# A change to a kernel

A Trainium2 kernel in Tile. Each change is traced through the code before it is run; then its result is given, and at the end why.

## The kernel

This version passes the check below. Parts that the changes do not touch are left out, as marked.

~~~python
import math
from contextlib import ExitStack
import concourse.bass as bass
import concourse.tile as tile
from concourse import mybir
from concourse.masks import make_causal_mask, make_identity
from concourse._compat import with_exitstack
F32 = mybir.dt.float32
BF16 = mybir.dt.bfloat16
F32R = mybir.dt.float32r
AF = mybir.ActivationFunctionType
ALU = mybir.AluOpType
AX = mybir.AxisListType
PSUM = bass.MemoryType.PSUM
P = 128
GT = 4
EPS_LN = 1e-5
@with_exitstack
def two_layer_sandwich(
    ctx: ExitStack,
    tc: tile.TileContext,
    x,
# ... lines 23 to 38 left out
):
    nc = tc.nc
    B, T, D = x.shape
    NT = B * T // P
    NG = NT // GT
    TB = T // P
    DC = D // P
    GW = GT * P
    H0 = f0_w1.shape[1]
    HC = H0 // P
    FF = f1_wg.shape[1]
    NS = FF // (4 * P)
    xf = x.flatten_outer_dims().rearrange("(t p) d -> p t d", p=P)
    of = out.flatten_outer_dims().rearrange("(t p) d -> p t d", p=P)
    keep = ctx.enter_context(tc.tile_pool(name="keep", bufs=1))
    ps_stack = ExitStack()
    ps = ps_stack.enter_context(tc.tile_pool(name="ps", bufs=2, space=PSUM))
    def ps_a(name):
        return ps.tile([P, 1024], F32, tag="a", name=name)
    def ps_t(name):
        return ps.tile([P, 512], F32, tag="t", name=name)
    def ps_o(name):
        return ps.tile([P, 512], F32, tag="o", name=name)
    ident = keep.tile([P, P], F32, tag="ident", name="ident")
    make_identity(nc, ident)
    cmask = keep.tile([P, P], F32, tag="cmask", name="cmask")
    make_causal_mask(nc, cmask, mask_val=-3.0e38)
    ones = keep.tile([P, P], F32, tag="ones", name="ones")
    nc.gpsimd.memset(ones, 1.0)
    eps_t = keep.tile([P, 1], F32, tag="eps", name="eps_t")
    nc.gpsimd.memset(eps_t, EPS_LN)
    x_sb = keep.tile([P, NT, D], F32, tag="x", name="x_sb")
    aw_stack, l0_stack = ExitStack(), ExitStack()
    aw = aw_stack.enter_context(tc.tile_pool(name="aw", bufs=1, side="right"))
    w0 = l0_stack.enter_context(tc.tile_pool(name="w0", bufs=1))
    s0 = l0_stack.enter_context(tc.tile_pool(name="s0", bufs=2))
    for t in range(GT):
        nc.sync.dma_start(out=x_sb[:, t, :], in_=xf[:, t, :])
    wq0 = w0.tile([P, DC, D], F32, tag="wq0", name="wq0")
    nc.scalar.dma_start(out=wq0, in_=a0_wq.rearrange("(c p) f -> p c f", p=P))
    wkv0 = w0.tile([P, DC, P], F32, tag="wkv0", name="wkv0")
    nc.scalar.dma_start(out=wkv0, in_=a0_wkv.rearrange("(c p) f -> p c f", p=P))
    bq0 = w0.tile([P, D], F32, tag="bq0", name="bq0")
    nc.scalar.dma_start(out=bq0, in_=a0_bq.partition_broadcast(P))
    bkv0 = w0.tile([P, P], F32, tag="bkv0", name="bkv0")
    nc.scalar.dma_start(out=bkv0, in_=a0_bkv.partition_broadcast(P))
    w1 = w0.tile([P, DC, H0], F32, tag="w1", name="w1")
    w2 = w0.tile([P, DC, H0], F32, tag="w2", name="w2")
    w3 = w0.tile([P, HC, D], F32, tag="w3", name="w3")
    w3f = w3.rearrange("p c d -> p (c d)")
    for wt, src in ((w1, f0_w1), (w2, f0_w2)):
        s = src.rearrange("(c p) f -> p c f", p=P)
        for c in range(DC):
            nc.sync.dma_start(out=wt[:, c, :], in_=s[:, c, :])
    for g in range(1, NG):
        for t in range(GT * g, GT * g + GT):
            nc.sync.dma_start(out=x_sb[:, t, :], in_=xf[:, t, :])
        if g == 1:
            nc.sync.dma_start(out=w3, in_=f0_w3.rearrange("(c p) d -> p c d", p=P))
    wq1 = aw.tile([P, DC, D], F32, tag="wq1", name="wq1")
    wkv1 = aw.tile([P, DC, 256], F32, tag="wkv1", name="wkv1")
    cos_t = aw.tile([P, TB, 32], F32, tag="cos", name="cos_t")
    sin_t = aw.tile([P, TB, 32], F32, tag="sin", name="sin_t")
    nc.sync.dma_start(out=wq1, in_=a1_wq.rearrange("(c p) f -> p c f", p=P))
    nc.sync.dma_start(out=wkv1, in_=a1_wkv.rearrange("(c p) f -> p c f", p=P))
    nc.sync.dma_start(out=cos_t, in_=rope_cos.rearrange("(t p) f -> p t f", p=P))
    nc.sync.dma_start(out=sin_t, in_=rope_sin.rearrange("(t p) f -> p t f", p=P))
    def ln_stats(pool, srcs, name):
        n = len(srcs)
        st = pool.tile([P, n, 6], F32, tag=f"st{n}", name=f"st_{name}")
        mv = pool.tile([P, n, 2], F32, tag=f"mv{n}", name=f"mv_{name}", bufs=4)
        rs = pool.tile([P, n], F32, tag=f"rs{n}", name=f"rs_{name}", bufs=4)
        for k, s in enumerate(srcs):
            nc.vector.bn_stats(out=st[:, k, :], in_=s)
            nc.vector.bn_aggr(out=mv[:, k, :], in_=st[:, k, :])
        nc.scalar.activation(rs, mv[:, :, 1], AF.Sqrt, bias=eps_t)
        nc.vector.reciprocal(rs, rs)
        return mv, rs
    def ln_apply(dst, src, mv, rs, k):
        nc.vector.tensor_scalar(
            dst, src, mv[:, k, 0:1], rs[:, k : k + 1], ALU.subtract, ALU.mult
        )
    def transpose4(src, name):
        pt = ps_t(f"pt_{name}")
        for c in range(4):
            nc.tensor.transpose(pt[:, c * P : (c + 1) * P], src[:, c * P : (c + 1) * P], ident)
        return pt
    def ln_group_T(pool, g, dst, name):
        tiles = [x_sb[:, GT * g + k, :] for k in range(GT)]
        mv, rs = ln_stats(pool, tiles, name)
        for k in range(GT):
            xn = pool.tile([P, D], F32, tag="xn", name=f"xn_{name}_{k}")
            ln_apply(xn, tiles[k], mv, rs, k)
            pt = transpose4(xn, f"{name}_{k}")
            nc.scalar.copy(
                dst[:, :, k * P : (k + 1) * P], pt.rearrange("p (c t) -> p c t", c=DC)
            )
    def ln_residual(pool, src, t, name):
        mv, rs = ln_stats(pool, [src], name)
        tmp = pool.tile([P, D], F32, tag="tmp", name=f"tmp_{name}")
        ln_apply(tmp, src, mv, rs, 0)
        nc.gpsimd.tensor_tensor(x_sb[:, t, :], x_sb[:, t, :], tmp, ALU.add)
    NGRP, HPG, HD = 4, 8, 16
    def l0_attn(g):
        tiles = [x_sb[:, GT * g + k, :] for k in range(GT)]
        mv, rs = ln_stats(s0, tiles, f"a0_{g}")
        aos = []
        for k in range(GT):
            nm = f"{g}_{k}"
            xn = s0.tile([P, D], F32, tag="xn", name=f"xna_{nm}")
            ln_apply(xn, tiles[k], mv, rs, k)
            pt = transpose4(xn, f"a0_{nm}")
            xT = s0.tile([P, DC, P], F32, tag="xT", name=f"xT_{nm}")
            nc.scalar.copy(xT.rearrange("p c t -> p (c t)"), pt)
            pa = ps_a(f"pqkv_{nm}")
            for c in range(DC):
                nc.tensor.matmul(
                    pa[:, :D], xT[:, c, :], wq0[:, c, :], start=(c == 0), stop=(c == DC - 1)
                )
            for c in range(DC):
                nc.tensor.matmul(
                    pa[:, D : D + P], xT[:, c, :], wkv0[:, c, :],
                    start=(c == 0), stop=(c == DC - 1),
                )
            q = s0.tile([P, NGRP, HPG, HD], F32, tag="q", name=f"q_{nm}")
            nc.vector.tensor_tensor(q.rearrange("p g h d -> p (g h d)"), pa[:, :D], bq0, ALU.add)
            kv = s0.tile([P, NGRP, 2, HD], F32, tag="kv", name=f"kv_{nm}")
            nc.vector.tensor_tensor(
                kv.rearrange("p g s d -> p (g s d)"), pa[:, D : D + P], bkv0, ALU.add
            )
            full = [P, NGRP, HPG, HD]
            nc.vector.tensor_tensor(
                q, q, kv[:, :, 0, :].unsqueeze(2).to_broadcast(full), ALU.mult
            )
            sc = s0.tile([P, NGRP * HPG, 1], F32, tag="sc", name=f"sc_{nm}")
            nc.vector.tensor_reduce(
                sc.rearrange("p h o -> p (h o)"), q.rearrange("p g h d -> p (g h) d"),
                AX.X, ALU.add,
            )
            mx = s0.tile([P, NGRP * HPG], F32, tag="mx", name=f"mx_{nm}")
            nc.vector.tensor_reduce(mx, sc, AX.X, ALU.max)
            at = s0.tile([P, NGRP * HPG, 1], F32, tag="at", name=f"at_{nm}")
            nc.vector.tensor_tensor(at, sc, mx.unsqueeze(2), ALU.subtract)
            nc.scalar.activation(at, at, AF.Exp, scale=1.0 / math.sqrt(HD))
            sm = s0.tile([P, NGRP * HPG], F32, tag="sm", name=f"sm_{nm}")
            nc.vector.tensor_reduce(sm, at, AX.X, ALU.add)
            nc.vector.reciprocal(sm, sm)
            nc.vector.tensor_tensor(at, at, sm.unsqueeze(2), ALU.mult)
            ao = s0.tile([P, NGRP, HPG, HD], F32, tag="ao", name=f"ao_{nm}", bufs=4)
            nc.vector.tensor_tensor(
                ao,
                at.rearrange("p (g h) o -> p g h o", g=NGRP).to_broadcast(full),
                kv[:, :, 1, :].unsqueeze(2).to_broadcast(full),
                ALU.mult,
            )
            aos.append(ao.rearrange("p g h d -> p (g h d)"))
        mv, rs = ln_stats(s0, aos, f"ao_{g}")
        for k in range(GT):
            ln_apply(aos[k], aos[k], mv, rs, k)
            nc.gpsimd.tensor_tensor(tiles[k], tiles[k], aos[k], ALU.add)
    def quantize(wf, name):
        n = wf.shape[1] // DC
        part = s0.tile([P, DC], F32, tag="part", name=f"part_{name}")
        for c in range(DC):
            junk = s0.tile([P, n], F32, tag="junk", name=f"junk_{name}_{c}", bufs=1)
            nc.scalar.activation(
                junk, wf[:, c * n : (c + 1) * n], AF.Abs, accum_out=part[:, c : c + 1]
            )
        pt = ps_o(f"psum_{name}")
        nc.tensor.matmul(pt[:, :DC], ones, part, start=True, stop=True)
        tot = s0.tile([P, 1], F32, tag="tot", name=f"tot_{name}")
        nc.vector.tensor_reduce(tot, pt[:, :DC], AX.X, ALU.add)
        th = s0.tile([P, 2], F32, tag="th", name=f"th_{name}")
        half = 0.5 / (P * DC * n)
        nc.vector.tensor_scalar(th[:, 0:1], tot, half, 0.5e-8, ALU.mult, ALU.add)
        nc.vector.tensor_scalar(th[:, 1:2], th[:, 0:1], -1.0, None, ALU.mult)
        for c in range(DC):
            w = wf[:, c * n : (c + 1) * n]
            neg = s0.tile([P, n], F32, tag="junk", name=f"neg_{name}_{c}", bufs=1)
            nc.vector.tensor_scalar(neg, w, th[:, 1:2], None, ALU.is_lt)
            nc.vector.scalar_tensor_tensor(w, w, th[:, 0:1], neg, ALU.is_gt, ALU.subtract)
    def l0_ffn_hidden(g, xT, chunks, hs):
        for hc in chunks:
            cols = slice(hc * P, (hc + 1) * P)
            pa = ps_a(f"ph0_{g}_{hc}")
            for half, wt in ((0, w1), (1, w2)):
                for c in range(DC):
                    nc.tensor.matmul(
                        pa[:, half * GW : (half + 1) * GW], wt[:, c, cols], xT[:, c, :],
                        start=(c == 0), stop=(c == DC - 1),
                    )
            sg = s0.tile([P, GW], F32, tag="sg", name=f"sg0_{g}_{hc}")
            nc.scalar.activation(sg, pa[:, :GW], AF.Sigmoid)
            h = s0.tile([P, GW], F32, tag="h", name=f"h0_{g}_{hc}", bufs=HC + 1)
            nc.vector.tensor_tensor(h, sg, pa[:, GW:], ALU.mult)
            hs.append(h)
    def l0_ffn_out(g, hs):
        for k in range(GT):
            po = ps_o(f"po0_{g}_{k}")
            for hc in range(HC):
                nc.tensor.matmul(
                    po, hs[hc][:, k * P : (k + 1) * P], w3[:, hc, :],
                    start=(hc == 0), stop=(hc == HC - 1),
                )
            ln_residual(s0, po, GT * g + k, f"f0_{g}_{k}")
    def l0_xT(g):
        xT = s0.tile([P, DC, GW], F32, tag="xTg", name=f"xTg_{g}", bufs=1)
        ln_group_T(s0, g, xT, f"f0_{g}")
        return xT
    l0_attn(0)
    quantize(w1.rearrange("p c f -> p (c f)"), "w1")
    quantize(w2.rearrange("p c f -> p (c f)"), "w2")
    xT = l0_xT(0)
    for g in range(NG):
        hs = []
        l0_ffn_hidden(g, xT, range(0, 5), hs)
        if g == 0:
            quantize(w3f, "w3")
        if g + 1 < NG:
            l0_attn(g + 1)
        l0_ffn_hidden(g, xT, range(5, HC), hs)
        if g + 1 < NG:
            xT = l0_xT(g + 1)
        l0_ffn_out(g, hs)
    l0_stack.close()
    ps_stack.close()
    at_stack = ExitStack()
    wc_pool = at_stack.enter_context(tc.tile_pool(name="wc", bufs=1))
    s1 = at_stack.enter_context(tc.tile_pool(name="s1", bufs=2))
    ps1 = at_stack.enter_context(tc.tile_pool(name="ps1", bufs=3, space=PSUM))
    wc1 = wc_pool.tile([P, DC, D], F32, tag="wc1", name="wc1")
    nc.sync.dma_start(out=wc1, in_=a1_wc.rearrange("(c p) f -> p c f", p=P))
    NH, NKV, DK = 16, 4, 32
    REP = NH // NKV
    QS = 1.0 / math.sqrt(DK)
    QK = D + NKV * DK
    NQ = T // GW
    def ring(name, dtype=F32, shape=(P, 1024)):
        return ps1.tile(list(shape), dtype, tag="a", name=name)
    identb = wc_pool.tile([P, P], BF16, tag="identb", name="identb")
    nc.vector.tensor_copy(identb, ident)
    cmaskb = wc_pool.tile([P, P], BF16, tag="cmaskb", name="cmaskb")
    nc.vector.tensor_copy(cmaskb, cmask)
    onesb = wc_pool.tile([P, P], BF16, tag="onesb", name="onesb")
    nc.gpsimd.memset(onesb, 1.0)
    blockb = wc_pool.tile([P, REP, DK], BF16, tag="blockb", name="blockb")
    nc.gpsimd.memset(blockb, 0.0)
    for r in range(REP):
        nc.gpsimd.memset(blockb[DK * r : DK * r + DK, r, :], 1.0)
    pms = []
    for k in range(3):
        pm = wc_pool.tile([P, GT, REP, DK], BF16, tag=f"pm{k}", name=f"pm{k}")
        nc.gpsimd.memset(pm, 0.0)
        pms.append(pm)
    n_pm = 0
    def in_pieces(m, name):
        nonlocal n_pm
        pm = pms[n_pm % 3]
        n_pm += 1
        r1 = s1.tile([P, GT, REP], F32, tag="r1", name=f"r1_{name}")
        nc.gpsimd.tensor_copy(pm[:, :, :, 0], m)
        nc.gpsimd.tensor_tensor(r1, m, pm[:, :, :, 0], ALU.subtract)
        nc.gpsimd.tensor_copy(pm[:, :, :, 1], r1)
        nc.gpsimd.tensor_tensor(pm[:, :, :, 2], r1, pm[:, :, :, 1], ALU.subtract)
        return pm
    def pieces_T(pm, name):
        pt = ring(f"pmt_{name}", BF16, (P, GT, P))
        for ii in range(GT):
            nc.tensor.transpose(pt[:, ii, :], pm[:, ii, :, :].rearrange("p r f -> p (r f)"), identb)
        mT = s1.tile([P, GW], BF16, tag="mT", name=f"mT_{name}", bufs=3)
        nc.scalar.copy(mT, pt.rearrange("p i t -> p (i t)"))
        return mT
    def transposed(src, pt, n=4):
        for c in range(n):
            nc.tensor.transpose(pt[:, c * P : (c + 1) * P], src[:, c * P : (c + 1) * P], ident)
# ... lines 314 to 317 left out
    def a1_start(b):
        st = Batch()
        st.b = b
        st.q, st.k, st.v = {}, {}, {}
        st.ln = [
            ln_stats(s1, [x_sb[:, b * TB + h * GT + k, :] for k in range(GT)], f"a1_{b}_{h}")
            for h in range(TB // GT)
        ]
        st.oT = {}
        return st
    def project_parts(st, i):
        nm = f"{st.b}_{i}"
        h = Task()
        G, ig = divmod(i, GT)
        cols = slice(ig * P, (ig + 1) * P)
        def first():
            if ig == 0:
                st.q[G] = [
                    s1.tile([P, REP, GW], F32R, tag="q4", name=f"q4_{nm}_{g}", bufs=7)
                    for g in range(NKV)
                ]
                st.k[G] = s1.tile([P, NKV, GW], F32R, tag="k4", name=f"k4_{nm}", bufs=3)
                st.v[G] = s1.tile([P, GT, NKV * DK], F32, tag="v", name=f"v_{nm}", bufs=3)
            mv, rs = st.ln[G]
            xn = s1.tile([P, D], F32, tag="xn", name=f"xn1_{nm}", bufs=1)
            ln_apply(xn, x_sb[:, st.b * TB + i, :], mv, rs, ig)
            pt = ring(f"pxt_{nm}")
            transposed(xn, pt)
            h.xT = s1.tile([P, DC, P], F32, tag="xT", name=f"xT1_{nm}", bufs=1)
            nc.scalar.copy(h.xT.rearrange("p c t -> p (c t)"), pt[:, :D])
        def second():
            pa = ring(f"pqkv1_{nm}")
            for c in range(DC):
                nc.tensor.matmul(
                    pa[:, :D], h.xT[:, c, :], wq1[:, c, :], start=(c == 0), stop=(c == DC - 1)
                )
            for c in range(DC):
                nc.tensor.matmul(
                    pa[:, D : D + 256], h.xT[:, c, :], wkv1[:, c, :],
                    start=(c == 0), stop=(c == DC - 1),
                )
            nc.scalar.copy(st.v[G][:, ig, :], pa[:, QK : QK + NKV * DK])
            nhk = QK // DK
            src = pa[:, :QK].rearrange("p (h f) -> p h f", f=DK)
            ra = s1.tile([P, nhk, DK], F32, tag="ra", name=f"ra_{nm}", bufs=1)
            nc.vector.tensor_tensor(
                ra, src, cos_t[:, i, :].unsqueeze(1).to_broadcast([P, nhk, DK]), ALU.mult
            )
            rb = s1.tile([P, nhk, DK], F32, tag="rb", name=f"rb_{nm}", bufs=1)
# ... lines 367 to 373 left out
            hk = s1.tile([P, NKV, 4, DK], F32R, tag="hl", name=f"hk_{nm}", bufs=3)
# ... lines 375 to 380 left out
        def q_halves(g):
            hq = s1.tile([P, REP, 2, 2, DK], F32R, tag="hl", name=f"hq_{nm}_{g}", bufs=3)
            qin = h.ra[:, g * REP : (g + 1) * REP, :]
            for s in range(2):
                nc.scalar.copy(hq[:, :, s, 0, :], qin)
            for s in range(2):
                nc.gpsimd.tensor_tensor(
                    hq[:, :, s, 1, :], qin, hq[:, :, s, 0, :].bitcast(F32), ALU.subtract
                )
            return hq.bitcast(F32).rearrange("p k s t f -> p (k s t f)")
        def third():
            pt = ring(f"pk4_{nm}")
            transposed(h.hk, pt)
            transposed(h.hq[0], pt[:, D:])
            h.hq += [q_halves(1), q_halves(2)]
            nc.scalar.copy(st.k[G][:, :, cols], pt[:, :D].rearrange("p (c t) -> p c t", c=NKV))
            nc.vector.tensor_copy(
                st.q[G][0][:, :, cols], pt[:, D:].rearrange("p (c t) -> p c t", c=REP)
            )
        def fourth():
            pt = ring(f"pq4_{nm}")
            transposed(h.hq[1], pt)
            transposed(h.hq[2], pt[:, D:])
            h.hq.append(q_halves(3))
            for u in range(2):
                src = pt[:, u * D : (u + 1) * D].rearrange("p (c t) -> p c t", c=REP)
                eng = nc.scalar.copy if u else nc.vector.tensor_copy
                eng(st.q[G][1 + u][:, :, cols], src)
        def fifth():
            pt = ring(f"pq5_{nm}")
            transposed(h.hq[3], pt)
            nc.vector.tensor_copy(
                st.q[G][3][:, :, cols], pt[:, :D].rearrange("p (c t) -> p c t", c=REP)
            )
        return [first, second, third, fourth, fifth]
    def two(pa, c0, c1):
        return pa.rearrange("p (e k) -> p e k", e=2)[:, :, c0:c1]
    def score_step(tk, ii, ch):
# ... lines 419 to 440 left out
    def maxima(tk):
        if tk.Q == 0:
            m = tk.mx[:, :, :, 0]
        else:
            m = s1.tile([P, GT, REP], F32, tag="mfin", name=f"mfin_{tk.nm}")
            nc.vector.tensor_reduce(m, tk.mx[:, :, :, : tk.Q + 1], AX.X, ALU.min)
        tk.pm = in_pieces(m, tk.nm)
    def maxima_T(tk):
        tk.mT = pieces_T(tk.pm, tk.nm)
    def prob_step(tk, j):
# ... lines 451 to 468 left out
        for pr in range(2):
            p = s1.tile([P, 2, GW], F32, tag="pT", name=f"pT_{tk.nm}_{j}_{pr}", bufs=6)
# ... lines 471 to 478 left out
    def value_step(tk, j):
# ... lines 480 to 482 left out
        if j == 0:
            tk.po = ps1.tile([P, 1024], F32, tag="o", name=f"po_{tk.nm}", bufs=1)
        for half, lhs in (
            (0, st.v[j // GT][:, j % GT, g * DK : (g + 1) * DK]), (GW, ones[:, :DK])
        ):
# ... lines 488 to 493 left out
        if j == last:
            tk.os = s1.tile([P, 2, GW], F32, tag="os", name=f"os_{tk.nm}", bufs=1)
            nc.scalar.copy(tk.os.rearrange("p s q -> p (s q)"), tk.po)
    def normalize_parts(tk):
        st = tk.st
        def first():
            pt = ring(f"psum_{tk.nm}")
            transposed(tk.os[:, 1, :], pt)
            rq = s1.tile([P, GT, REP], F32, tag="rq", name=f"rq_{tk.nm}")
            nc.vector.reciprocal(
                rq, pt[:, :GW].rearrange("p (i r f) -> p i r f", i=GT, r=REP)[:, :, :, 0]
            )
            tk.pr = in_pieces(rq, f"s{tk.nm}")
        def second():
            tk.rT = pieces_T(tk.pr, f"s{tk.nm}")
        def third():
            if tk.g == 0:
                st.oT[tk.Q] = s1.tile([P, NKV, GW], F32, tag="oT", name=f"oT_{tk.nm}", bufs=1)
            pb = ring(f"prb_{tk.nm}")
            nc.tensor.matmul(
                pb[:, :GW], blockb.rearrange("p r f -> p (r f)"), tk.rT, start=True, stop=True
            )
            nc.vector.tensor_tensor(st.oT[tk.Q][:, tk.g, :], tk.os[:, 0, :], pb[:, :GW], ALU.mult)
        return [first, second, third]
    def output_parts(st, Q):
        def part(i2):
            nm = f"{st.b}_{Q}_{i2}"
            py = ring(f"py_{nm}")
            for ii in (i2, i2 + 1):
                half = py[:, (ii - i2) * D : (ii - i2 + 1) * D]
                for c in range(DC):
                    nc.tensor.matmul(
                        half, st.oT[Q][:, c, ii * P : (ii + 1) * P], wc1[:, c, :],
                        start=(c == 0), stop=(c == DC - 1),
                    )
            ys = [py[:, k * D : (k + 1) * D] for k in range(2)]
            mv, rs = ln_stats(s1, ys, f"y_{nm}")
            for k in range(2):
                xt = x_sb[:, st.b * TB + GT * Q + i2 + k, :]
                tmp = s1.tile([P, D], F32, tag="tmp", name=f"tmpy_{nm}_{k}")
                ln_apply(tmp, ys[k], mv, rs, k)
                nc.gpsimd.tensor_tensor(xt, xt, tmp, ALU.add)
        return [lambda: part(0), lambda: part(2)]
    tasks = []
    for b in range(B):
        for Q in range(NQ):
            for g in range(NKV):
                tk = Task()
                tk.b, tk.Q, tk.g, tk.n, tk.nm = b, Q, g, len(tasks), f"{b}_{Q}_{g}"
                tk.pT = {}
                tasks.append(tk)
    batches = {}
    def batch(b):
        if b not in batches:
            batches[b] = a1_start(b)
        return batches[b]
    due = {}
    def later(step, parts, apart=1):
        for k, f in enumerate(parts):
            due.setdefault(step + k * apart, []).append(f)
    w1a = None
    wg, wu = {}, {}
    wgv = f1_wg.rearrange("(c p) f -> p c f", p=P)
    wuv = f1_wu.rearrange("(c p) f -> p c f", p=P)
    def load_gate_up(pool, S):
        cols = slice(S * 4 * P, (S + 1) * 4 * P)
        for d, src, n in ((wg, wgv, "wg"), (wu, wuv, "wu")):
            d[S] = pool.tile([P, DC, 4 * P], F32, tag=f"{n}{S}", name=f"{n}{S}")
            nc.sync.dma_start(out=d[S], in_=src[:, :, cols])
    with tc.manual_schedule(engines={mybir.EngineType.PE}):
# ... lines 564 to 571 left out
        LEAD = 2
        pos = 0
        def scores_up_to(n):
            nonlocal pos
            while pos < min(n, len(s_steps)):
                tk, ii, ch = s_steps[pos]
                if ii == 0 and ch == 0:
                    tk.st = batch(tk.b)
                    tk.mx = s1.tile([P, GT, REP, NQ], F32, tag="mxs", name=f"mxs_{tk.nm}", bufs=3)
                score_step(tk, ii, ch)
                pos += 1
                if pos == len(s_steps) or s_steps[pos][0] is not tk:
                    maxima(tk)
# ... lines 585 to 590 left out
        t0 = 0
# ... lines 592 to 604 left out
        def values(step):
            ptk, pj = prev.pop(0)
            value_step(ptk, pj)
            if pj == GT * ptk.Q + GT - 1:
                parts = normalize_parts(ptk)
                if ptk.g == NKV - 1:
                    parts = parts + output_parts(ptk.st, ptk.Q)
                later(step + 1, parts)
        for step, (tk, j) in enumerate(t_steps):
# ... lines 614 to 616 left out
            if nxt is not None:
# ... lines 618 to 620 left out
                scores_up_to(want)
                if before < s_end[nxt.n] <= pos:
                    later(step + 1, [lambda nxt=nxt: maxima_T(nxt)])
            if len(prev) > 1:
                values(step)
            prob_step(tk, j)
            prev.append((tk, j))
            if step == len(t_steps) - 3 * GT * NQ:
                aw_stack.close()
                w1a = ctx.enter_context(tc.tile_pool(name="w1a", bufs=1, side="right"))
                load_gate_up(w1a, 0)
        n = len(t_steps)
        while prev:
            values(n)
            n += 1
        while due:
            step = min(due)
            for f in due.pop(step):
                f()
    at_stack.close()
    ps = ctx.enter_context(tc.tile_pool(name="ps2", bufs=2, space=PSUM))
    w1b = ctx.enter_context(tc.tile_pool(name="w1b", bufs=1))
    s2 = ctx.enter_context(tc.tile_pool(name="s2", bufs=2))
    for S in range(1, NS):
        load_gate_up(w1b, S)
    wd = w1b.tile([P, NS * 4, D], F32, tag="wd", name="wd")
    wdv = f1_wd.rearrange("(f p) d -> p f d", p=P)
    for S in range(NS):
        nc.sync.dma_start(out=wd[:, 4 * S : 4 * S + 4, :], in_=wdv[:, 4 * S : 4 * S + 4, :])
    def f1_hidden(g, S, xT):
        nm = f"{g}_{S}"
        h = s2.tile([P, 4, GW], F32, tag=f"h{S}", name=f"h1_{nm}", bufs=1)
        ab = s2.tile([P, 4, GW], F32, tag="ab", name=f"ab_{nm}", bufs=1)
        for j in range(4):
            cols = slice(j * P, (j + 1) * P)
            pa = ps_a(f"ph1_{nm}_{j}")
            for half, wt in ((0, wg[S]), (1, wu[S])):
                for c in range(DC):
                    nc.tensor.matmul(
                        pa[:, half * GW : (half + 1) * GW], wt[:, c, cols], xT[:, c, :],
                        start=(c == 0), stop=(c == DC - 1),
                    )
            sg = s2.tile([P, GW], F32, tag="sg", name=f"sg1_{nm}_{j}")
            nc.scalar.activation(sg, pa[:, :GW], AF.Sigmoid)
            nc.vector.tensor_tensor(sg, sg, pa[:, :GW], ALU.mult)
            nc.vector.tensor_tensor(h[:, j, :], sg, pa[:, GW:], ALU.mult)
            nc.scalar.activation(ab[:, j, :], h[:, j, :], AF.Abs)
        g1 = s2.tile([P, 3, GW], BF16, tag="g1", name=f"g1_{nm}", bufs=1)
        g2 = s2.tile([P, 2, GW], BF16, tag="g2", name=f"g2_{nm}", bufs=1)
        g3 = s2.tile([P, GW], BF16, tag="g3", name=f"g3_{nm}", bufs=1)
# ... lines 671 to 673 left out
        sa = s2.tile([P, 2, GW], BF16, tag="sa", name=f"sa_{nm}", bufs=1)
        sb = s2.tile([P, 2, GW], BF16, tag="sb", name=f"sb_{nm}", bufs=1)
# ... lines 676 to 686 left out
        return h
    def f1_out(g, k, hs):
        t = GT * g + k
        po = ps_o(f"po1_{g}_{k}")
        for S in range(NS):
            for j in range(4):
                nc.tensor.matmul(
                    po, hs[S][:, j, k * P : (k + 1) * P], wd[:, 4 * S + j, :],
                    start=(S == 0 and j == 0), stop=(S == NS - 1 and j == 3),
                )
        ln_residual(s2, po, t, f"f1_{g}_{k}")
        nc.sync.dma_start(out=of[:, t, :], in_=x_sb[:, t, :])
    def f1_xT(g):
        xT = s2.tile([P, DC, GW], F32, tag="xTg", name=f"xTg1_{g}", bufs=1)
        ln_group_T(s2, g, xT, f"f1_{g}")
        return xT
    xT = f1_xT(0)
    for g in range(NG):
        hs = [f1_hidden(g, S, xT) for S in range(NS)]
# ... lines 706 to 713 left out
):
# ... lines 715 to 717 left out
    def lay(a):
        return np.ascontiguousarray(a)
    def hidden_columns(w):
        w = np.asarray(w)
        d, f = w.shape
        return lay(w.reshape(d, f // 512, 128, 4).transpose(0, 1, 3, 2).reshape(d, f))
# ... lines 724 to 727 left out
    cos, sin = np.cos(ang), np.sin(ang)
# ... lines 729 to 748 left out
    for name, a in ins.items():
        arrays[f"in_{name}"] = a
        args.append(
            nc.dram_tensor(f"in_{name}", a.shape, mybir.dt.from_np(a.dtype), kind="ExternalInput").ap()
        )
    shape = tuple(np.shape(L0_attn_x))
    args.append(nc.dram_tensor("out", shape, F32, kind="ExternalOutput").ap())
# ... lines 756 to 760 left out
~~~

## The check

Each version is built for the chip and then run in the instruction-level simulator with its race detector on. The run must end, and the outputs must be finite and agree with the reference within bounds. A version can fail by a data race, a semaphore race, a deadlock, NaN or inf, wrong values, a read of memory that it has not written, or a refusal by the build. The simulator fills memory that was never written with NaN and refuses most reads of bytes that still belong to an earlier tile. Tile gives a tile its slot at its first write; tiles of one tag take their slots in the order in which the code first writes them, while other ready work may be reordered; a deadlock over slots is found when the kernel is built.

## Change 1, to the kernel above

~~~diff
--- before.py
+++ after.py
@@ -58,7 +58,7 @@
     def ps_t(name):
         return ps.tile([P, 512], F32, tag="t", name=name)
     def ps_o(name):
-        return ps.tile([P, 512], F32, tag="o", name=name)
+        return ps.tile([P, 512], F32, tag="o", name=name, bufs=4)
     ident = keep.tile([P, P], F32, tag="ident", name="ident")
     make_identity(nc, ident)
     cmask = keep.tile([P, P], F32, tag="cmask", name="cmask")
@@ -68,41 +68,41 @@
     eps_t = keep.tile([P, 1], F32, tag="eps", name="eps_t")
     nc.gpsimd.memset(eps_t, EPS_LN)
     x_sb = keep.tile([P, NT, D], F32, tag="x", name="x_sb")
-    aw_stack, l0_stack = ExitStack(), ExitStack()
-    aw = aw_stack.enter_context(tc.tile_pool(name="aw", bufs=1, side="right"))
+    aw_stack, l0_stack, p0_stack = ExitStack(), ExitStack(), ExitStack()
+    p0 = p0_stack.enter_context(tc.tile_pool(name="p0", bufs=1, side="right"))
     w0 = l0_stack.enter_context(tc.tile_pool(name="w0", bufs=1))
     s0 = l0_stack.enter_context(tc.tile_pool(name="s0", bufs=2))
-    for t in range(GT):
-        nc.sync.dma_start(out=x_sb[:, t, :], in_=xf[:, t, :])
-    wq0 = w0.tile([P, DC, D], F32, tag="wq0", name="wq0")
+    wq0 = p0.tile([P, DC, D], F32, tag="wq0", name="wq0")
     nc.scalar.dma_start(out=wq0, in_=a0_wq.rearrange("(c p) f -> p c f", p=P))
-    wkv0 = w0.tile([P, DC, P], F32, tag="wkv0", name="wkv0")
+    wkv0 = p0.tile([P, DC, P], F32, tag="wkv0", name="wkv0")
     nc.scalar.dma_start(out=wkv0, in_=a0_wkv.rearrange("(c p) f -> p c f", p=P))
-    bq0 = w0.tile([P, D], F32, tag="bq0", name="bq0")
+    bq0 = p0.tile([P, D], F32, tag="bq0", name="bq0")
     nc.scalar.dma_start(out=bq0, in_=a0_bq.partition_broadcast(P))
-    bkv0 = w0.tile([P, P], F32, tag="bkv0", name="bkv0")
+    bkv0 = p0.tile([P, P], F32, tag="bkv0", name="bkv0")
     nc.scalar.dma_start(out=bkv0, in_=a0_bkv.partition_broadcast(P))
-    w1 = w0.tile([P, DC, H0], F32, tag="w1", name="w1")
-    w2 = w0.tile([P, DC, H0], F32, tag="w2", name="w2")
-    w3 = w0.tile([P, HC, D], F32, tag="w3", name="w3")
-    w3f = w3.rearrange("p c d -> p (c d)")
-    for wt, src in ((w1, f0_w1), (w2, f0_w2)):
+    w1 = w0.tile([P, DC, H0], F32R, tag="w1", name="w1")
+    w2 = w0.tile([P, DC, H0], F32R, tag="w2", name="w2")
+    w3 = w0.tile([P, HC, D], F32R, tag="w3", name="w3")
+    def big(name, dtype):
+        return s0.tile([P, DC * H0], dtype, tag="raw", name=name)
+    def load_x(t0, t1):
+        for t in range(t0, t1):
+            nc.sync.dma_start(out=x_sb[:, t, :], in_=xf[:, t, :])
+    def load_w(src, name):
+        raw = big(f"raw_{name}", F32)
         s = src.rearrange("(c p) f -> p c f", p=P)
-        for c in range(DC):
-            nc.sync.dma_start(out=wt[:, c, :], in_=s[:, c, :])
-    for g in range(1, NG):
-        for t in range(GT * g, GT * g + GT):
-            nc.sync.dma_start(out=x_sb[:, t, :], in_=xf[:, t, :])
-        if g == 1:
-            nc.sync.dma_start(out=w3, in_=f0_w3.rearrange("(c p) d -> p c d", p=P))
-    wq1 = aw.tile([P, DC, D], F32, tag="wq1", name="wq1")
-    wkv1 = aw.tile([P, DC, 256], F32, tag="wkv1", name="wkv1")
-    cos_t = aw.tile([P, TB, 32], F32, tag="cos", name="cos_t")
-    sin_t = aw.tile([P, TB, 32], F32, tag="sin", name="sin_t")
-    nc.sync.dma_start(out=wq1, in_=a1_wq.rearrange("(c p) f -> p c f", p=P))
-    nc.sync.dma_start(out=wkv1, in_=a1_wkv.rearrange("(c p) f -> p c f", p=P))
-    nc.sync.dma_start(out=cos_t, in_=rope_cos.rearrange("(t p) f -> p t f", p=P))
-    nc.sync.dma_start(out=sin_t, in_=rope_sin.rearrange("(t p) f -> p t f", p=P))
+        n, f = s.shape[1:]
+        for c in range(0, n, max(1, n // DC)):
+            e = min(n, c + max(1, n // DC))
+            nc.sync.dma_start(
+                out=raw[:, c * f : e * f].rearrange("p (c f) -> p c f", f=f), in_=s[:, c:e, :]
+            )
+        return raw
+    load_x(0, GT)
+    raw1 = load_w(f0_w1, "w1")
+    load_x(GT, 2 * GT)
+    raw2 = load_w(f0_w2, "w2")
+    load_x(2 * GT, NT)
     def ln_stats(pool, srcs, name):
         n = len(srcs)
         st = pool.tile([P, n, 6], F32, tag=f"st{n}", name=f"st_{name}")
@@ -118,18 +118,17 @@
         nc.vector.tensor_scalar(
             dst, src, mv[:, k, 0:1], rs[:, k : k + 1], ALU.subtract, ALU.mult
         )
-    def transpose4(src, name):
-        pt = ps_t(f"pt_{name}")
+    def transpose4(src, pt):
         for c in range(4):
             nc.tensor.transpose(pt[:, c * P : (c + 1) * P], src[:, c * P : (c + 1) * P], ident)
-        return pt
     def ln_group_T(pool, g, dst, name):
         tiles = [x_sb[:, GT * g + k, :] for k in range(GT)]
         mv, rs = ln_stats(pool, tiles, name)
         for k in range(GT):
             xn = pool.tile([P, D], F32, tag="xn", name=f"xn_{name}_{k}")
             ln_apply(xn, tiles[k], mv, rs, k)
-            pt = transpose4(xn, f"{name}_{k}")
+            pt = ps_t(f"pt_{name}_{k}")
+            transpose4(xn, pt)
             nc.scalar.copy(
                 dst[:, :, k * P : (k + 1) * P], pt.rearrange("p (c t) -> p c t", c=DC)
             )
@@ -139,127 +138,219 @@
         ln_apply(tmp, src, mv, rs, 0)
         nc.gpsimd.tensor_tensor(x_sb[:, t, :], x_sb[:, t, :], tmp, ALU.add)
     NGRP, HPG, HD = 4, 8, 16
+    NA = NGRP * HPG
+    full = [P, NGRP, HPG, HD]
+    ln0, qs, kvs = {}, {}, {}
+    def l0_stats(g, ks=range(GT)):
+        srcs = [x_sb[:, GT * g + k, :] for k in ks]
+        mv, rs = ln_stats(s0, srcs, f"a0_{g}_{ks[0]}")
+        for n, k in enumerate(ks):
+            ln0[GT * g + k] = (mv, rs, n)
+    def l0_project(t):
+        xn = s0.tile([P, D], F32, tag="xn", name=f"xna_{t}")
+        ln_apply(xn, x_sb[:, t, :], *ln0.pop(t))
+        pt = ps_o(f"pt_a0_{t}") if t < 3 * GT else ps_a(f"pt_a0_{t}")[:, :D]
+        transpose4(xn, pt)
+        xT = s0.tile([P, DC, P], F32, tag="xT", name=f"xT_{t}")
+        nc.scalar.copy(xT.rearrange("p c t -> p (c t)"), pt)
+        pa = ps_a(f"pqkv_{t}")
+        for c in range(DC):
+            nc.tensor.matmul(
+                pa[:, :D], xT[:, c, :], wq0[:, c, :], start=(c == 0), stop=(c == DC - 1)
+            )
+        for c in range(DC):
+            nc.tensor.matmul(
+                pa[:, D : D + P], xT[:, c, :], wkv0[:, c, :],
+                start=(c == 0), stop=(c == DC - 1),
+            )
+        q = s0.tile([P, D], F32, tag="q", name=f"q_{t}", bufs=7)
+        kv = s0.tile([P, NGRP, 2, HD], F32, tag="kv", name=f"kv_{t}", bufs=8)
+        kvf = kv.rearrange("p g s d -> p (g s d)")
+        nc.scalar.copy(q, pa[:, :D])
+        nc.scalar.copy(kvf, pa[:, D : D + P])
+        nc.gpsimd.tensor_tensor(q, q, bq0, ALU.add)
+        nc.gpsimd.tensor_tensor(kvf, kvf, bkv0, ALU.add)
+        q4 = q.rearrange("p (g h d) -> p g h d", g=NGRP, h=HPG)
+        nc.gpsimd.tensor_tensor(
+            q4, q4, kv[:, :, 0, :].unsqueeze(2).to_broadcast(full), ALU.mult
+        )
+        qs[t], kvs[t] = q, kv
     def l0_attn(g):
-        tiles = [x_sb[:, GT * g + k, :] for k in range(GT)]
-        mv, rs = ln_stats(s0, tiles, f"a0_{g}")
+        ts = [GT * g + k for k in range(GT)]
+        sc = s0.tile([P, GT * NA, 1], F32, tag="sc", name=f"sc_{g}", bufs=1)
+        for k, t in enumerate(ts):
+            nc.vector.tensor_reduce(
+                sc[:, k * NA : (k + 1) * NA, 0],
+                qs[t].rearrange("p (h d) -> p h d", d=HD), AX.X, ALU.add,
+            )
+        mx = s0.tile([P, GT * NA], F32, tag="mx", name=f"mx_{g}", bufs=1)
+        nc.vector.tensor_reduce(mx, sc, AX.X, ALU.max)
+        at = s0.tile([P, GT * NA, 1], F32, tag="at", name=f"at_{g}", bufs=1)
+        nc.vector.tensor_tensor(at, sc, mx.unsqueeze(2), ALU.subtract)
+        nc.scalar.activation(at, at, AF.Exp, scale=1.0 / math.sqrt(HD))
+        sm = s0.tile([P, GT * NA], F32, tag="sm", name=f"sm_{g}", bufs=1)
+        nc.vector.tensor_reduce(sm, at, AX.X, ALU.add)
+        nc.vector.reciprocal(sm, sm)
+        nc.vector.tensor_tensor(at, at, sm.unsqueeze(2), ALU.mult)
         aos = []
-        for k in range(GT):
-            nm = f"{g}_{k}"
-            xn = s0.tile([P, D], F32, tag="xn", name=f"xna_{nm}")
-            ln_apply(xn, tiles[k], mv, rs, k)
-            pt = transpose4(xn, f"a0_{nm}")
-            xT = s0.tile([P, DC, P], F32, tag="xT", name=f"xT_{nm}")
-            nc.scalar.copy(xT.rearrange("p c t -> p (c t)"), pt)
-            pa = ps_a(f"pqkv_{nm}")
-            for c in range(DC):
-                nc.tensor.matmul(
-                    pa[:, :D], xT[:, c, :], wq0[:, c, :], start=(c == 0), stop=(c == DC - 1)
-                )
-            for c in range(DC):
-                nc.tensor.matmul(
-                    pa[:, D : D + P], xT[:, c, :], wkv0[:, c, :],
-                    start=(c == 0), stop=(c == DC - 1),
-                )
-            q = s0.tile([P, NGRP, HPG, HD], F32, tag="q", name=f"q_{nm}")
-            nc.vector.tensor_tensor(q.rearrange("p g h d -> p (g h d)"), pa[:, :D], bq0, ALU.add)
-            kv = s0.tile([P, NGRP, 2, HD], F32, tag="kv", name=f"kv_{nm}")
+        for k, t in enumerate(ts):
+            ao = qs.pop(t)
             nc.vector.tensor_tensor(
-                kv.rearrange("p g s d -> p (g s d)"), pa[:, D : D + P], bkv0, ALU.add
-            )
-            full = [P, NGRP, HPG, HD]
-            nc.vector.tensor_tensor(
-                q, q, kv[:, :, 0, :].unsqueeze(2).to_broadcast(full), ALU.mult
-            )
-            sc = s0.tile([P, NGRP * HPG, 1], F32, tag="sc", name=f"sc_{nm}")
-            nc.vector.tensor_reduce(
-                sc.rearrange("p h o -> p (h o)"), q.rearrange("p g h d -> p (g h) d"),
-                AX.X, ALU.add,
-            )
-            mx = s0.tile([P, NGRP * HPG], F32, tag="mx", name=f"mx_{nm}")
-            nc.vector.tensor_reduce(mx, sc, AX.X, ALU.max)
-            at = s0.tile([P, NGRP * HPG, 1], F32, tag="at", name=f"at_{nm}")
-            nc.vector.tensor_tensor(at, sc, mx.unsqueeze(2), ALU.subtract)
-            nc.scalar.activation(at, at, AF.Exp, scale=1.0 / math.sqrt(HD))
-            sm = s0.tile([P, NGRP * HPG], F32, tag="sm", name=f"sm_{nm}")
-            nc.vector.tensor_reduce(sm, at, AX.X, ALU.add)
-            nc.vector.reciprocal(sm, sm)
-            nc.vector.tensor_tensor(at, at, sm.unsqueeze(2), ALU.mult)
-            ao = s0.tile([P, NGRP, HPG, HD], F32, tag="ao", name=f"ao_{nm}", bufs=4)
-            nc.vector.tensor_tensor(
-                ao,
-                at.rearrange("p (g h) o -> p g h o", g=NGRP).to_broadcast(full),
-                kv[:, :, 1, :].unsqueeze(2).to_broadcast(full),
+                ao.rearrange("p (g h d) -> p g h d", g=NGRP, h=HPG),
+                at[:, k * NA : (k + 1) * NA, :]
+                .rearrange("p (g h) o -> p g h o", g=NGRP).to_broadcast(full),
+                kvs.pop(t)[:, :, 1, :].unsqueeze(2).to_broadcast(full),
                 ALU.mult,
             )
-            aos.append(ao.rearrange("p g h d -> p (g h d)"))
+            aos.append(ao)
         mv, rs = ln_stats(s0, aos, f"ao_{g}")
-        for k in range(GT):
+        for k, t in enumerate(ts):
             ln_apply(aos[k], aos[k], mv, rs, k)
-            nc.gpsimd.tensor_tensor(tiles[k], tiles[k], aos[k], ALU.add)
-    def quantize(wf, name):
-        n = wf.shape[1] // DC
+            nc.gpsimd.tensor_tensor(x_sb[:, t, :], x_sb[:, t, :], aos[k], ALU.add)
+    NQC = H0
+    def junk_tile(name):
+        return s0.tile([P, 2, GW], F32, tag="hl", name=name, bufs=4).rearrange("p s t -> p (s t)").bitcast(BF16)
+    def quant_sums(raw, name):
         part = s0.tile([P, DC], F32, tag="part", name=f"part_{name}")
         for c in range(DC):
-            junk = s0.tile([P, n], F32, tag="junk", name=f"junk_{name}_{c}", bufs=1)
             nc.scalar.activation(
-                junk, wf[:, c * n : (c + 1) * n], AF.Abs, accum_out=part[:, c : c + 1]
-            )
-        pt = ps_o(f"psum_{name}")
+                junk_tile(f"abs_{name}_{c}")[:, :NQC], raw[:, c * NQC : (c + 1) * NQC], AF.Abs,
+                accum_out=part[:, c : c + 1],
+            )
+        return part
+    def quant_limits(part, name, pt):
         nc.tensor.matmul(pt[:, :DC], ones, part, start=True, stop=True)
         tot = s0.tile([P, 1], F32, tag="tot", name=f"tot_{name}")
         nc.vector.tensor_reduce(tot, pt[:, :DC], AX.X, ALU.add)
-        th = s0.tile([P, 2], F32, tag="th", name=f"th_{name}")
-        half = 0.5 / (P * DC * n)
+        th = s0.tile([P, 2], F32, tag="th", name=f"th_{name}", bufs=3)
+        half = 0.5 / (P * DC * NQC)
         nc.vector.tensor_scalar(th[:, 0:1], tot, half, 0.5e-8, ALU.mult, ALU.add)
         nc.vector.tensor_scalar(th[:, 1:2], th[:, 0:1], -1.0, None, ALU.mult)
+        return th
+    def quant_apply(wt, raw, th, c):
+        w = raw[:, c * NQC : (c + 1) * NQC]
+        neg = junk_tile(f"neg_{c}")[:, :NQC]
+        nc.vector.tensor_scalar(neg, w, th[:, 1:2], None, ALU.is_lt)
+        nc.vector.scalar_tensor_tensor(
+            wt.rearrange("p c f -> p (c f)")[:, c * NQC : (c + 1) * NQC],
+            w, th[:, 0:1], neg, ALU.is_gt, ALU.subtract,
+        )
+    def l0_xT_stats(g):
+        mv, rs = ln_stats(s0, [x_sb[:, GT * g + k, :] for k in range(GT)], f"f0_{g}")
+        xT = big(f"xTg_{g}", F32R)[:, : 2 * DC * GW].rearrange("p (s c t) -> p s c t", s=2, c=DC)
+        return xT, mv, rs
+    def l0_xT(g, k, xs, pt):
+        xT, mv, rs = xs
+        xn = s0.tile([P, D], F32, tag="xn", name=f"xnf_{g}_{k}")
+        ln_apply(xn, x_sb[:, GT * g + k, :], mv, rs, k)
+        transpose4(xn, pt)
+        src = pt.rearrange("p (c t) -> p c t", c=DC)
+        cols = slice(k * P, (k + 1) * P)
+        nc.scalar.copy(xT[:, 0, :, cols], src)
+        nc.vector.tensor_tensor(
+            xT[:, 1, :, cols], src, xT[:, 0, :, cols].bitcast(F32), ALU.subtract
+        )
+    def l0_hidden(g, hc, xT):
+        cols = slice(hc * P, (hc + 1) * P)
+        pa = ps_a(f"ph0_{g}_{hc}")
+        for half, wt in ((0, w1), (1, w2)):
+            for c in range(DC):
+                for s in range(2):
+                    nc.tensor.matmul(
+                        pa[:, half * GW : (half + 1) * GW], wt[:, c, cols], xT[:, s, c, :],
+                        start=(c == 0 and s == 0), stop=(c == DC - 1 and s == 1),
+                    )
+        h = s0.tile([P, GW], F32, tag="h", name=f"h0_{g}_{hc}")
+        nc.scalar.activation(h, pa[:, :GW], AF.Sigmoid)
+        nc.vector.tensor_tensor(h, h, pa[:, GW:], ALU.mult)
+        hl = s0.tile([P, 2, GW], F32R, tag="hl", name=f"hl0_{g}_{hc}", bufs=4)
+        nc.scalar.copy(hl[:, 0, :], h)
+        nc.gpsimd.tensor_tensor(hl[:, 1, :], h, hl[:, 0, :].bitcast(F32), ALU.subtract)
+        return hl
+    pos0 = {}
+    def l0_out(g, hc, hl):
+        if hc == 0:
+            pos0[g] = [ps_o(f"po0_{g}_{k}") for k in range(GT)]
+        for k in range(GT):
+            for s in range(2):
+                nc.tensor.matmul(
+                    pos0[g][k], hl[:, s, k * P : (k + 1) * P], w3[:, hc, :],
+                    start=(hc == 0 and s == 0), stop=(hc == HC - 1 and s == 1),
+                )
+        if hc == HC - 1:
+            po = pos0.pop(g)
+            mv, rs = ln_stats(s0, po, f"f0o_{g}")
+            for k in range(GT):
+                tmp = s0.tile([P, D], F32, tag="xn", name=f"tmp_{g}_{k}")
+                ln_apply(tmp, po[k], mv, rs, k)
+                xt = x_sb[:, GT * g + k, :]
+                nc.gpsimd.tensor_tensor(xt, xt, tmp, ALU.add)
+    with tc.manual_schedule(engines={mybir.EngineType.PE}):
+        l0_stats(0, range(1))
+        l0_stats(0, range(1, GT))
+        for t in range(0, 3):
+            l0_project(t)
+        part1 = quant_sums(raw1, "w1")
+        l0_project(3)
+        l0_stats(1)
+        l0_project(4)
+        th1 = quant_limits(part1, "w1", ps_o("psum_w1"))
         for c in range(DC):
-            w = wf[:, c * n : (c + 1) * n]
-            neg = s0.tile([P, n], F32, tag="junk", name=f"neg_{name}_{c}", bufs=1)
-            nc.vector.tensor_scalar(neg, w, th[:, 1:2], None, ALU.is_lt)
-            nc.vector.scalar_tensor_tensor(w, w, th[:, 0:1], neg, ALU.is_gt, ALU.subtract)
-    def l0_ffn_hidden(g, xT, chunks, hs):
-        for hc in chunks:
-            cols = slice(hc * P, (hc + 1) * P)
-            pa = ps_a(f"ph0_{g}_{hc}")
-            for half, wt in ((0, w1), (1, w2)):
-                for c in range(DC):
-                    nc.tensor.matmul(
-                        pa[:, half * GW : (half + 1) * GW], wt[:, c, cols], xT[:, c, :],
-                        start=(c == 0), stop=(c == DC - 1),
-                    )
-            sg = s0.tile([P, GW], F32, tag="sg", name=f"sg0_{g}_{hc}")
-            nc.scalar.activation(sg, pa[:, :GW], AF.Sigmoid)
-            h = s0.tile([P, GW], F32, tag="h", name=f"h0_{g}_{hc}", bufs=HC + 1)
-            nc.vector.tensor_tensor(h, sg, pa[:, GW:], ALU.mult)
-            hs.append(h)
-    def l0_ffn_out(g, hs):
+            quant_apply(w1, raw1, th1, c)
+        raw3 = load_w(f0_w3, "w3")
+        part2 = quant_sums(raw2, "w2")
+        l0_project(5)
+        l0_attn(0)
+        l0_project(6)
+        l0_project(7)
+        th2 = quant_limits(part2, "w2", ps_o("psum_w2"))
+        for c in range(DC):
+            quant_apply(w2, raw2, th2, c)
+        l0_stats(2)
+        xs = l0_xT_stats(0)
+        l0_project(8)
+        l0_project(9)
+        l0_attn(1)
+        l0_project(10)
+        l0_project(11)
         for k in range(GT):
-            po = ps_o(f"po0_{g}_{k}")
+            l0_xT(0, k, xs, ps_o(f"pt_f0_{k}"))
+        part3 = quant_sums(raw3, "w3")
+        l0_stats(3)
+        LAG = 3
+        pend = []
+        for g in range(NG):
+            nxt = None
             for hc in range(HC):
-                nc.tensor.matmul(
-                    po, hs[hc][:, k * P : (k + 1) * P], w3[:, hc, :],
-                    start=(hc == 0), stop=(hc == HC - 1),
-                )
-            ln_residual(s0, po, GT * g + k, f"f0_{g}_{k}")
-    def l0_xT(g):
-        xT = s0.tile([P, DC, GW], F32, tag="xTg", name=f"xTg_{g}", bufs=1)
-        ln_group_T(s0, g, xT, f"f0_{g}")
-        return xT
-    l0_attn(0)
-    quantize(w1.rearrange("p c f -> p (c f)"), "w1")
-    quantize(w2.rearrange("p c f -> p (c f)"), "w2")
-    xT = l0_xT(0)
-    for g in range(NG):
-        hs = []
-        l0_ffn_hidden(g, xT, range(0, 5), hs)
-        if g == 0:
-            quantize(w3f, "w3")
-        if g + 1 < NG:
-            l0_attn(g + 1)
-        l0_ffn_hidden(g, xT, range(5, HC), hs)
-        if g + 1 < NG:
-            xT = l0_xT(g + 1)
-        l0_ffn_out(g, hs)
+                pend.append((g, hc, l0_hidden(g, hc, xs[0])))
+                if g == 0:
+                    if hc == 0:
+                        th3 = quant_limits(part3, "w3", ps_a("psum_w3"))
+                        for c in range(DC):
+                            quant_apply(w3, raw3, th3, c)
+                    if hc in (2, 3, 5, 6):
+                        l0_project(3 * GT + (hc if hc < 4 else hc - 1) - 2)
+                    if hc == 6:
+                        p0_stack.close()
+                        aw = aw_stack.enter_context(tc.tile_pool(name="aw", bufs=1, side="right"))
+                        wq1 = aw.tile([P, DC, D], F32, tag="wq1", name="wq1")
+                        wkv1 = aw.tile([P, DC, 256], F32, tag="wkv1", name="wkv1")
+                        nc.sync.dma_start(out=wq1, in_=a1_wq.rearrange("(c p) f -> p c f", p=P))
+                        nc.sync.dma_start(out=wkv1, in_=a1_wkv.rearrange("(c p) f -> p c f", p=P))
+                if len(pend) > LAG:
+                    l0_out(*pend.pop(0))
+                if g + 1 < NG:
+                    if hc == 1 and g > 0:
+                        l0_attn(g + 1)
+                    if hc == 6:
+                        nxt = l0_xT_stats(g + 1)
+                    if hc in (8, 9):
+                        pt = ps_a(f"pt_f{g + 1}_{hc}")
+                        for u in range(2):
+                            l0_xT(g + 1, 2 * (hc - 8) + u, nxt, pt[:, u * D : (u + 1) * D])
+            xs = nxt
+        while pend:
+            l0_out(*pend.pop(0))
     l0_stack.close()
     ps_stack.close()
     at_stack = ExitStack()
@@ -267,6 +358,10 @@
     s1 = at_stack.enter_context(tc.tile_pool(name="s1", bufs=2))
     ps1 = at_stack.enter_context(tc.tile_pool(name="ps1", bufs=3, space=PSUM))
     wc1 = wc_pool.tile([P, DC, D], F32, tag="wc1", name="wc1")
+    cos_t = wc_pool.tile([P, TB, 32], F32, tag="cos", name="cos_t")
+    sin_t = wc_pool.tile([P, TB, 32], F32, tag="sin", name="sin_t")
+    nc.sync.dma_start(out=cos_t, in_=rope_cos.rearrange("(t p) f -> p t f", p=P))
+    nc.sync.dma_start(out=sin_t, in_=rope_sin.rearrange("(t p) f -> p t f", p=P))
     nc.sync.dma_start(out=wc1, in_=a1_wc.rearrange("(c p) f -> p c f", p=P))
     NH, NKV, DK = 16, 4, 32
     REP = NH // NKV
@@ -339,7 +434,7 @@
                 st.k[G] = s1.tile([P, NKV, GW], F32R, tag="k4", name=f"k4_{nm}", bufs=3)
                 st.v[G] = s1.tile([P, GT, NKV * DK], F32, tag="v", name=f"v_{nm}", bufs=3)
             mv, rs = st.ln[G]
-            xn = s1.tile([P, D], F32, tag="xn", name=f"xn1_{nm}", bufs=1)
+            xn = s1.tile([P, D], F32, tag="xn", name=f"xn1_{nm}")
             ln_apply(xn, x_sb[:, st.b * TB + i, :], mv, rs, ig)
             pt = ring(f"pxt_{nm}")
             transposed(xn, pt)
@@ -530,7 +625,7 @@
             mv, rs = ln_stats(s1, ys, f"y_{nm}")
             for k in range(2):
                 xt = x_sb[:, st.b * TB + GT * Q + i2 + k, :]
-                tmp = s1.tile([P, D], F32, tag="tmp", name=f"tmpy_{nm}_{k}")
+                tmp = s1.tile([P, D], F32, tag="xn", name=f"tmpy_{nm}_{k}")
                 ln_apply(tmp, ys[k], mv, rs, k)
                 nc.gpsimd.tensor_tensor(xt, xt, tmp, ALU.add)
         return [lambda: part(0), lambda: part(2)]
@@ -639,6 +734,8 @@
                 f()
     at_stack.close()
     ps = ctx.enter_context(tc.tile_pool(name="ps2", bufs=2, space=PSUM))
+    def ps_o(name):
+        return ps.tile([P, 512], F32, tag="o", name=name)
     w1b = ctx.enter_context(tc.tile_pool(name="w1b", bufs=1))
     s2 = ctx.enter_context(tc.tile_pool(name="s2", bufs=2))
     for S in range(1, NS):
~~~

### Trace

1. The hunks in order.
   - `ps_o` gets `bufs=4` in the first PSUM pool.
   - The layer-0 attention weights move to a right-side pool `p0`. `w1`, `w2`, `w3` become F32R, filled from staging tiles of tag "raw" (2 slots). `aw` and its loads move later.
   - `transpose4` takes its PSUM tile as an argument.
   - Layer 0 is rewritten: `l0_stats`, `l0_project`, `l0_attn`, split quantization, F32R hi/lo operands, tag "hl" (4 slots), `q` 7 slots, `kv` 8 slots, and PE in code order.
   - `cos_t`/`sin_t` go to `wc_pool`. In `s1`, `xn` gets two slots and shares them with `tmpy`.
   - `ps_o` is defined again for the second PSUM pool.

2. PSUM space. Tag "a" is 4 KiB, so 2 banks × 2 = 4; "o" is 1 bank × 4 = 4. Would "t" (2 banks) make ten? `ps_t` is now called only in `ln_group_T`, whose remaining caller is `f1_xT`, after `ps` is rebound to "ps2". The first pool therefore holds 8 banks. The second has 4 + 2 + 2 = 8, because `ps_o` is redefined without `bufs=4` before `f1_out` runs. Closed by that redefinition.

3. SBUF. H0 is not printed. `bias`-free shapes give D = 512 (`transpose4` covers four chunks), and projections 0..15 imply NT = 16. Trying HC = 11 (H0 = 1408), in bytes: keep 34308; w0 3 × 22528 = 67584; raw 45056; hl 16384; xn and xT 8192; q 14336; kv 4096; sc, mx, at, sm 2048; h 4096; p0 12800; statistics and thresholds about 832. The sum is 209732, against about 208 KiB, so about 3 KiB remain. HC = 10 is easier; HC = 12 would exceed. The schedule uses hc up to 9 and a junk tile of at most 2048 columns. The total cannot be fixed without H0, and this remains a risk. In layer 1, cos/sin add 2 KiB, `xn` adds 2 KiB and the removed `tmp` frees 4 KiB, so the left side is unchanged when `w1a` opens.

4. Staging tag "raw", 2 slots: raw1, raw2, raw3, xTg_0, xTg_1 and so on, in first-write order. raw3 waits for `quant_apply(w1, ...)`; xTg_0 waits for w2's; xTg_1, written at g=0 hc=8, waits for w3's, done at hc=0. xTg_2, at g=1 hc=8, waits for xTg_0, last read in g=0. All waits point backwards. For `load_w` with w3, n = 11 gives steps 0,2,...,10 with `e=min(...)`, covering 11 × 512 = 5632 columns. xT takes 4096 of those.

5. Tag "hl", 4 slots, holds both junk tiles and `hl0`. At g=0 hc=0, hl0_0 is live and four `neg` tiles follow before `l0_out(0)`, which needs w3. Could neg_3 want hl0_0's slot? The scheduler takes a slot from a free pool, and each `neg` is released by its `scalar_tensor_tensor`, so three free slots serve four negs. Later `len(pend) > LAG` lets hl 0,1,2,3 live together, exactly four, before `l0_out` frees the first. At hc=4 the freed slot is used. No cycle.

6. Tag "q", 7 slots. Projections 0–5 give six live; `l0_attn(0)` frees four; 6–9 bring six; `l0_attn(1)` frees four; 10 and 11 leave q8–q11. In g=0 the index expression gives t = 12 at hc=2, 13 at 3, 14 at 5, 15 at 6. That makes eight, q8–q15, while `l0_attn(2)` stands at g=1 hc=1. Does q_15 deadlock?
   q_15's write is `nc.scalar.copy(q, pa[:, :D])`. It waits for the release of q8, whose last reader is the gpsimd add in `l0_attn(2)`. That block uses DVE, ACT and GpSimd, and its inputs q8–q11, kv8–kv11 were all produced earlier; it has no matmul. Only PE is held to code order by `engines={mybir.EngineType.PE}`.
   Its tags are sc, mx, at, sm (freed by attention 1) and st4/mv4/rs4, where the code-earlier tile is f0_1, needing only x after `l0_attn(1)`. f0o_0 is at g=1 hc=2, after the attention at hc=1. So attention 2 can run ahead of q_15.

7. While q_15 waits, pa_15 holds one "a" slot, and hidden chunks proceed through the other. kv has exactly eight, 8–15, in 8 slots. mv4 has a0_3, f0_1, ao_2 live, three of four. Closed: the shortage is a stall at worst.

8. Tag "o". pt_a0 for `t < 3 * GT`, psum_w1, psum_w2, pt_f0 all retire before `pos0[0]`; later transposes use `ps_a`. `pos0[1]` first writes at g=1 hc=3; `pos0[0]` finishes at g=1 hc=2 (three pending from g=0) and DVE releases it without PE. Each po has its own bank, so the four interleaved accumulation groups do not clear each other's has_written bits. The Trainium skill's page on PSUM says a start clears the bank in the quadrants written; `start=(hc == 0 and s == 0)` occurs once per tile.

9. Operands. Both matmul operands in the FFN are F32R, produced by ACT, DVE or GpSimd writes into F32R tiles. The low half subtracts the bitcast high half, so the sum restores x closely; ternary weights are exact. `l0_xT`'s subtract has one PSUM input, meeting the one-PSUM-input rule of the PSUM page of the Trainium skill. GpSimd reads only `q`, `kv`, `bq0`, `bkv0`, all SBUF: pa is first copied out by ACT. `junk_tile` bitcasts 1024 F32 to 2048 BF16; 0/1 is exact there, and `accum_out` stays F32. The size-changing bitcast is used on a flattened view; nothing printed refuses it.

10. Values. `half = 0.5 / (P * DC * NQC)` with NQC = H0 equals the old n for all three weights, since w3 has HC·D = DC·H0 columns. Attention batches the same row-wise formula; `ao` overwrites q only after its `tensor_reduce`. `ln0.pop(t)` gives (mv, rs, n), matching `ln_apply`.

11. Pool exchange. `p0_stack.close()` comes after project 15, its last user; `wq1`'s DMA waits on those readers, including the gpsimd adds waiting on q_15, which step 6 frees. No later layer-0 DMA stands behind it on sync. Reads of `cos_t`/`sin_t` are in `second` (partly left out), after their loads. The shared `xn` tag in `s1` follows PE code order, and each tmp depends on an earlier py.

12. Weighing. The riskiest new access is q_15's write with eight live q tiles in seven slots; it closes because `l0_attn(2)` needs no PE work and only PE is held to code order. The remaining risks are the tight space with unprinted H0 and that early scheduling. The forecast is a pass.

Verdict before the run: it passes the check (chance of passing: 77 in 100).

### Result

The version passed the check. It also gave the right result on a Trainium2 chip.

## Why change 1 passed

A near version deadlocked:

~~~text
DeadlockException: Deadlock detected!
Tile xnf_1_1_1063 (needed by I-1064, InstTensorScalarPtr from kernel.py::111) is waiting for a slot of tag 'xn' of pool 's0' (bufs=3); all of that tag's slots are held by xna_14_846, xna_15_902, xnf_1_0_1055.
Tile pt_a0_14_848 (needed by I-849, InstMatmult from kernel.py::116) is waiting for a slot of tag 'o' of pool 'ps' (bufs=4); all of that tag's slots are held by po0_0_0_772, po0_0_1_773, po0_0_2_774, po0_0_3_775.
If the tiles on a line above must be live at the same time, raise bufs= for their tag or give some of them another tag.
  line 845, in kernel: with tile.TileContext(nc) as tc:
~~~

From that version to this one (the hunks that bear on the fault; 9 others are left out):

~~~diff
--- before.py
+++ after.py
@@ -141,7 +148,7 @@
             ln0[GT * g + k] = (mv, rs, n)
     def l0_project(t):
-        xn = s0.tile([P, D], F32, tag="xn", name=f"xna_{t}", bufs=3)
+        xn = s0.tile([P, D], F32, tag="xn", name=f"xna_{t}")
         ln_apply(xn, x_sb[:, t, :], *ln0.pop(t))
-        pt = ps_o(f"pt_a0_{t}")
+        pt = ps_o(f"pt_a0_{t}") if t < 3 * GT else ps_a(f"pt_a0_{t}")[:, :D]
         transpose4(xn, pt)
         xT = s0.tile([P, DC, P], F32, tag="xT", name=f"xT_{t}")
@@ -318,24 +326,20 @@
                 if g == 0:
                     if hc == 0:
-                        th3 = quant_limits(w3, part3, "w3")
+                        th3 = quant_limits(part3, "w3", ps_a("psum_w3"))
                         for c in range(DC):
-                            quant_apply(w3, th3, junk, c)
-                    if hc in (1, 2, 4, 5):
-                        l0_project(3 * GT + (hc if hc < 3 else hc - 1) - 1)
-                    if hc == 5:
+                            quant_apply(w3, raw3, th3, c)
+                    if hc in (2, 3, 5, 6):
+                        l0_project(3 * GT + (hc if hc < 4 else hc - 1) - 2)
+                    if hc == 6:
                         p0_stack.close()
                         aw = aw_stack.enter_context(tc.tile_pool(name="aw", bufs=1, side="right"))
                         wq1 = aw.tile([P, DC, D], F32, tag="wq1", name="wq1")
                         wkv1 = aw.tile([P, DC, 256], F32, tag="wkv1", name="wkv1")
-                        cos_t = aw.tile([P, TB, 32], F32, tag="cos", name="cos_t")
-                        sin_t = aw.tile([P, TB, 32], F32, tag="sin", name="sin_t")
                         nc.sync.dma_start(out=wq1, in_=a1_wq.rearrange("(c p) f -> p c f", p=P))
                         nc.sync.dma_start(out=wkv1, in_=a1_wkv.rearrange("(c p) f -> p c f", p=P))
-                        nc.sync.dma_start(out=cos_t, in_=rope_cos.rearrange("(t p) f -> p t f", p=P))
-                        nc.sync.dma_start(out=sin_t, in_=rope_sin.rearrange("(t p) f -> p t f", p=P))
                 if len(pend) > LAG:
                     l0_out(*pend.pop(0))
                 if g + 1 < NG:
-                    if hc == 3:
+                    if hc == 1 and g > 0:
                         l0_attn(g + 1)
                     if hc == 6:
~~~

The place most likely to break was tag "o" of pool `ps`, which has four slots. At g=0, hc=3, `len(pend) > LAG` first holds, and `l0_out` takes all four: `pos0[g] = [ps_o(f"po0_{g}_{k}") for k in range(GT)]`. They stay held until the matmuls of `hc == HC - 1` and the DVE reads after them. `l0_project(14)` and `l0_project(15)` come between, at hc=5 and hc=6, and PE keeps code order under `tc.manual_schedule(engines={mybir.EngineType.PE})`.

In the near version, `pt = ps_o(f"pt_a0_{t}")` put those transposes in tag "o", with t=14 at hc=4. Its message says so: `pt_a0_14_848` waits while `po0_0_0_772` to `po0_0_3_775` hold the slots. The transpose precedes on PE the matmuls that would finish the po tiles, so neither can move. The line on `xnf_1_1_1063` likely follows: `xna_14_846` is read by that stuck transpose, and `xna_15_902` and `xnf_1_0_1055` by later PE work.

The passing code holds because of `if t < 3 * GT else ps_a(f"pt_a0_{t}")[:, :D]`: from t=12 the transposes use tag "a", whose tiles are emptied by ScalarE and VectorE reads needing no later PE work. The rule comes from the code and the message: a tile first written on an engine kept in code order must not wait for a slot freed only by later work on that engine.

The trace in hindsight. Step 8 decided it: "later transposes use `ps_a`" is the line that prevents the near version's deadlock, though the last step ranked `q_15` as the riskier wait. One clause of step 9 is false: GpSimd reads more than `q`, `kv`, `bq0` and `bkv0`, since `l0_attn`, `l0_hidden` and `l0_out` also give it `x_sb`, `aos`, `h`, `hl` and `tmp`; these are in SBUF too, so its conclusion stands. Recounted: project 14 falls at hc=5 and 15 at hc=6, `pos0[0]` opens at hc=3 and closes at g=1, hc=2, and eight q tiles meet seven slots. The space sum of 209732 bytes follows from its terms but rested on a guessed HC = 11, and the cos/sin size on an unprinted T. The result settles that the space fits, that attention 2 can run ahead of `q_15`, and that the build accepts the BF16 bitcast in `junk_tile`.

To carry over. When PE is pinned to code order and accumulators hold every slot of a PSUM tag across several loop trips, check that no PE instruction between their first and last matmul needs a new tile of that tag.
